# Extra ordering steps in the layer-norm statistics and the key-masking code, with two scratch columns and a removed tail wait

A Trainium2 kernel in raw Bass, reviewed for correctness before it was run.

## The reference

~~~python
import numpy as np
import jax
import jax.numpy as jnp
def _softmax(x, axis=-1):
    return jax.nn.softmax(x, axis=axis)
def _gelu(x):
    return jax.nn.gelu(x, approximate=True)
def _silu(x):
    return jax.nn.silu(x)
def _sigmoid(x):
    return jax.nn.sigmoid(x)
def _layernorm(x, axis=-1, eps=1e-05):
    m = jnp.mean(x, axis=axis, keepdims=True)
    v = jnp.var(x, axis=axis, keepdims=True)
    return (x - m) / jnp.sqrt(v + eps)
def _scatter_add(tgt, idx, src, axis=0):
    return tgt.at[idx].add(src)
def _segment_sum(src, seg, n):
    return jax.ops.segment_sum(src, seg, n)
kernel_name = 'mk_macaron_d2_jaxref_r8_4c7148'
def setup_inputs(seed: int=0):
    np.random.seed(seed)
    _w = jnp.asarray
    def _L0_attn_setup():
        import jax, jax.numpy as jnp
        import numpy as np
        B, L, D = (2, 256, 128)
        H, HD = (16, 64)
        LD = 32
        key = jax.random.key(seed)
        ks = jax.random.split(key, 6)
        s = lambda fan_in: 1.0 / np.sqrt(fan_in)
        x_bld = jax.random.normal(ks[0], (B, L, D), dtype=jnp.float32)
        Wq = jax.random.normal(ks[1], (D, H, HD), dtype=jnp.float32) * s(D)
        Wkv_down = jax.random.normal(ks[2], (D, LD), dtype=jnp.float32) * s(D)
        Wk_up = jax.random.normal(ks[3], (LD, H, HD), dtype=jnp.float32) * s(LD)
        Wv_up = jax.random.normal(ks[4], (LD, H, HD), dtype=jnp.float32) * s(LD)
        Wout = jax.random.normal(ks[5], (H, HD, D), dtype=jnp.float32) * s(H * HD)
        return {'x_bld': x_bld, 'Wq': Wq, 'Wkv_down': Wkv_down, 'Wk_up': Wk_up, 'Wv_up': Wv_up, 'Wout': Wout}
    _L0_attn_in = _L0_attn_setup()
    def _L0_ffn_setup():
        import jax, jax.numpy as jnp
        import numpy as np
        HIDDEN = 128
        INTER = 512
        key = jax.random.key(seed)
        k1, k2, k3, k4, k5 = jax.random.split(key, 5)
        hidden_states = jax.random.normal(k1, (4, 256, HIDDEN), dtype=jnp.float32)
        W1 = jax.random.normal(k2, (HIDDEN, INTER), dtype=jnp.float32) * (1.0 / np.sqrt(HIDDEN))
        b1 = jax.random.normal(k3, (INTER,), dtype=jnp.float32) * 0.02
        W2 = jax.random.normal(k4, (INTER, HIDDEN), dtype=jnp.float32) * (1.0 / np.sqrt(INTER))
        b2 = jax.random.normal(k5, (HIDDEN,), dtype=jnp.float32) * 0.02
        return {'hidden_states': hidden_states, 'W1': W1, 'b1': b1, 'W2': W2, 'b2': b2}
    _L0_ffn_in = _L0_ffn_setup()
    def _L1_attn_setup():
        import jax, jax.numpy as jnp
        import numpy as np
        import math
        N_HEAD = 16
        HEAD_QKV = 128
        WM_DECAY_LENGTH = 256
        WM_DECAY_RATE = 1.0
        WM_ECHOIC = 16
        def decay_weight_matrix(n):
            dl = WM_DECAY_LENGTH - WM_ECHOIC + 1
            nums = jnp.linspace(0.0, 1.0, dl)
            decay_values = 1.0 - jnp.power(nums, 1.0 / (np.e * WM_DECAY_RATE))
            decay_values = jnp.concatenate([jnp.ones(WM_ECHOIC - 1), decay_values])
            decay_values = decay_values[:n]
            idx = jnp.arange(n)[:, None] - jnp.arange(n)[None, :]
            mat = decay_values[jnp.clip(idx, 0, n - 1)]
            return jnp.tril(mat).astype(jnp.float32)
        key = jax.random.key(seed)
        k1, k2, k3 = jax.random.split(key, 3)
        B, T, C = (2, 256, 128)
        x = jax.random.normal(k1, (B, T, C), dtype=jnp.float32)
        W_attn = jax.random.normal(k2, (C, 3 * HEAD_QKV), dtype=jnp.float32) * (1.0 / math.sqrt(C))
        W_proj = jax.random.normal(k3, (HEAD_QKV, C), dtype=jnp.float32) * (1.0 / math.sqrt(HEAD_QKV))
        return {'x': x, 'W_attn': W_attn, 'W_proj': W_proj}
    _L1_attn_in = _L1_attn_setup()
    def _L1_ffn_setup():
        import jax, jax.numpy as jnp
        import numpy as np
        BLOCK = 16
        _GRID = jnp.array([0.0, 0.5, 1.0, 1.5, 2.0, 3.0, 4.0, 6.0], dtype=jnp.float32)
        _MID = jnp.array([0.25, 0.75, 1.25, 1.75, 2.5, 3.5, 5.0], dtype=jnp.float32)
        def fp4_quant_dequant(x):
            shape = x.shape
            xb = x.reshape(shape[:-1] + (shape[-1] // BLOCK, BLOCK))
            scale = jnp.max(jnp.abs(xb), axis=-1, keepdims=True) / 6.0
            scale = jnp.maximum(scale, jnp.float32(1e-12))
            xn = xb / scale
            idx = jnp.searchsorted(_MID, jnp.abs(xn))
            q = _GRID[idx] * jnp.sign(xn) * scale
            return q.reshape(shape)
        def fp4_linear(x, w):
            xq = fp4_quant_dequant(x)
            wq = fp4_quant_dequant(w)
            return jnp.einsum('bsk,nk->bsn', xq, wq)
        key = jax.random.key(seed)
        k1, k2, k3, k4 = jax.random.split(key, 4)
        H, I = (128, 352)
        x = jax.random.normal(k1, (4, 512, H), dtype=jnp.float32)
        w_gate = jax.random.normal(k2, (I, H), dtype=jnp.float32) * 0.02
        w_up = jax.random.normal(k3, (I, H), dtype=jnp.float32) * 0.02
        w_down = jax.random.normal(k4, (H, I), dtype=jnp.float32) * 0.02
        return {'x': x, 'w_gate': w_gate, 'w_up': w_up, 'w_down': w_down}
    _L1_ffn_in = _L1_ffn_setup()
    _d = {'L0_attn_x_bld': _L0_attn_in['x_bld'], 'L0_attn_Wq': _L0_attn_in['Wq'], 'L0_attn_Wkv_down': _L0_attn_in['Wkv_down'], 'L0_attn_Wk_up': _L0_attn_in['Wk_up'], 'L0_attn_Wv_up': _L0_attn_in['Wv_up'], 'L0_attn_Wout': _L0_attn_in['Wout'], 'L0_ffn_W1': _L0_ffn_in['W1'], 'L0_ffn_b1': _L0_ffn_in['b1'], 'L0_ffn_W2': _L0_ffn_in['W2'], 'L0_ffn_b2': _L0_ffn_in['b2'], 'L1_attn_W_attn': _L1_attn_in['W_attn'], 'L1_attn_W_proj': _L1_attn_in['W_proj'], 'L1_ffn_w_gate': _L1_ffn_in['w_gate'], 'L1_ffn_w_up': _L1_ffn_in['w_up'], 'L1_ffn_w_down': _L1_ffn_in['w_down']}
    _x0 = _d['L0_attn_x_bld']
    _d['L0_attn_x_bld'] = jax.random.normal(jax.random.fold_in(jax.random.key(seed), 1), (8, 512, 128), dtype=_x0.dtype)
    del _x0
    return _d
def reference(L0_attn_x_bld, L0_attn_Wq, L0_attn_Wkv_down, L0_attn_Wk_up, L0_attn_Wv_up, L0_attn_Wout, L0_ffn_W1, L0_ffn_b1, L0_ffn_W2, L0_ffn_b2, L1_attn_W_attn, L1_attn_W_proj, L1_ffn_w_gate, L1_ffn_w_up, L1_ffn_w_down):
    def _L0_attn_ref(x_bld, Wq, Wkv_down, Wk_up, Wv_up, Wout):
        import jax, jax.numpy as jnp
        import numpy as np
        B, L, D = (2, 256, 128)
        H, HD = (16, 64)
        LD = 32
        q_blhd = jnp.einsum('bld,dhk->blhk', x_bld, Wq)
        latent_bll = jnp.einsum('bld,dc->blc', x_bld, Wkv_down)
        k_blhd = jnp.einsum('blc,chk->blhk', latent_bll, Wk_up)
        v_blhd = jnp.einsum('blc,chk->blhk', latent_bll, Wv_up)
        attn = jnp.einsum('bqhd,bkhd->bhqk', q_blhd, k_blhd) / jnp.sqrt(jnp.asarray(HD, dtype=x_bld.dtype))
        l = x_bld.shape[1]
        mask = (jnp.arange(l)[None, :] <= jnp.arange(l)[:, None])[None, None]
        neg_inf = jnp.finfo(attn.dtype).min
        attn = jax.nn.softmax(jnp.where(mask, attn, neg_inf), axis=-1)
        y_blhd = jnp.einsum('bhqk,bkhd->bqhd', attn, v_blhd)
        return jnp.einsum('bqhd,hdo->bqo', y_blhd, Wout)
    def _L0_ffn_ref(hidden_states, W1, b1, W2, b2):
        import jax, jax.numpy as jnp
        import numpy as np
        HIDDEN = 128
        INTER = 512
        h = jax.nn.relu(jnp.einsum('bsh,hi->bsi', hidden_states, W1) + b1)
        return jnp.einsum('bsi,ih->bsh', h, W2) + b2
    def _L1_attn_ref(x, W_attn, W_proj):
        import jax, jax.numpy as jnp
        import numpy as np
        import math
        N_HEAD = 16
        HEAD_QKV = 128
        WM_DECAY_LENGTH = 256
        WM_DECAY_RATE = 1.0
        WM_ECHOIC = 16
        def decay_weight_matrix(n):
            dl = WM_DECAY_LENGTH - WM_ECHOIC + 1
            nums = jnp.linspace(0.0, 1.0, dl)
            decay_values = 1.0 - jnp.power(nums, 1.0 / (np.e * WM_DECAY_RATE))
            decay_values = jnp.concatenate([jnp.ones(WM_ECHOIC - 1), decay_values])
            decay_values = decay_values[:n]
            idx = jnp.arange(n)[:, None] - jnp.arange(n)[None, :]
            mat = decay_values[jnp.clip(idx, 0, n - 1)]
            return jnp.tril(mat).astype(jnp.float32)
        B, T, C = x.shape
        hd = HEAD_QKV // N_HEAD
        qkv = x @ W_attn
        q, k, v = jnp.split(qkv, 3, axis=-1)
        q = q.reshape(B, T, N_HEAD, hd).transpose(0, 2, 1, 3)
        k = k.reshape(B, T, N_HEAD, hd).transpose(0, 2, 1, 3)
        v = v.reshape(B, T, N_HEAD, hd).transpose(0, 2, 1, 3)
        att = jnp.einsum('bhqd,bhkd->bhqk', q, k) * (1.0 / math.sqrt(hd))
        causal = jnp.tril(jnp.ones((T, T), dtype=bool))
        att = jnp.where(causal, att, -jnp.inf)
        att = jax.nn.softmax(att, axis=-1)
        att = att * decay_weight_matrix(T)
        y = jnp.einsum('bhqk,bhkd->bhqd', att, v)
        y = y.transpose(0, 2, 1, 3).reshape(B, T, HEAD_QKV)
        return y @ W_proj
    def _L1_ffn_ref(x, w_gate, w_up, w_down):
        import jax, jax.numpy as jnp
        import numpy as np
        BLOCK = 16
        _GRID = jnp.array([0.0, 0.5, 1.0, 1.5, 2.0, 3.0, 4.0, 6.0], dtype=jnp.float32)
        _MID = jnp.array([0.25, 0.75, 1.25, 1.75, 2.5, 3.5, 5.0], dtype=jnp.float32)
        def fp4_quant_dequant(x):
            shape = x.shape
            xb = x.reshape(shape[:-1] + (shape[-1] // BLOCK, BLOCK))
            scale = jnp.max(jnp.abs(xb), axis=-1, keepdims=True) / 6.0
            scale = jnp.maximum(scale, jnp.float32(1e-12))
            xn = xb / scale
            idx = jnp.searchsorted(_MID, jnp.abs(xn))
            q = _GRID[idx] * jnp.sign(xn) * scale
            return q.reshape(shape)
        def fp4_linear(x, w):
            xq = fp4_quant_dequant(x)
            wq = fp4_quant_dequant(w)
            return jnp.einsum('bsk,nk->bsn', xq, wq)
        gate = fp4_linear(x, w_gate)
        y = fp4_linear(x, w_up)
        h = jax.nn.silu(gate) * y
        return fp4_linear(h, w_down)
    x = L0_attn_x_bld
    x = x + 0.5 * _L0_ffn_ref(_layernorm(x, axis=-1), L0_ffn_W1, L0_ffn_b1, L0_ffn_W2, L0_ffn_b2)
    x = x + _L0_attn_ref(_layernorm(x, axis=-1), L0_attn_Wq, L0_attn_Wkv_down, L0_attn_Wk_up, L0_attn_Wv_up, L0_attn_Wout)
    x = x + 0.5 * _L0_ffn_ref(_layernorm(x, axis=-1), L0_ffn_W1, L0_ffn_b1, L0_ffn_W2, L0_ffn_b2)
    x = x + 0.5 * _L1_ffn_ref(_layernorm(x, axis=-1), L1_ffn_w_gate, L1_ffn_w_up, L1_ffn_w_down)
    x = x + _L1_attn_ref(_layernorm(x, axis=-1), L1_attn_W_attn, L1_attn_W_proj)
    x = x + 0.5 * _L1_ffn_ref(_layernorm(x, axis=-1), L1_ffn_w_gate, L1_ffn_w_up, L1_ffn_w_down)
    return x
_drawn_inputs = setup_inputs
def setup_inputs(seed=0):
    import zlib
    import numpy as np
    out = dict(_drawn_inputs(seed))
    spreads = {}
    factors = {'L0_ffn_b1': 4.997,
     'L0_ffn_b2': 3.195,
     'L1_ffn_w_gate': 7.394,
     'L1_ffn_w_up': 7.296,
     'L1_ffn_w_down': 7.356}
    for name, (base, spread) in spreads.items():
        noise = np.random.default_rng([zlib.crc32(name.encode()), seed]).standard_normal(out[name].shape)
        drawn = base * np.exp(spread * noise) if base else spread * noise
        out[name] = jnp.asarray(drawn.astype(out[name].dtype))
    for name, factor in factors.items():
        out[name] = (out[name] * factor).astype(out[name].dtype)
    return out
~~~

## The kernel before

This version passed the check below.

Parts that the change does not touch are left out, as marked.

~~~python
from contextlib import ExitStack
from types import SimpleNamespace
import numpy as np
import concourse.bass as bass
from concourse import mybir
F32 = mybir.dt.float32
F32R = mybir.dt.float32r
BF16 = mybir.dt.bfloat16
U32 = mybir.dt.uint32
ALU = mybir.AluOpType
ACT = mybir.ActivationFunctionType
AX = mybir.AxisListType.X
P = 128
B, L, D = 8, 512, 128
T = L // P
INTER = 512
C1 = INTER // P
H = 16
G = 4
NG = H // G
LD, HD = 32, 64
HD2 = 8
FI = 352
FT = (FI + P - 1) // P
FR = FI - (FT - 1) * P
BLK = 16
EPS = 1e-5
NEG = -1e30
ROWS = 96
UNITS = 10
PCOL = (0, 512, 1024, 896)
PW = 1280
NAT_PIECES = (((0, 3, 0),), ((0, 0, 0), (0, 2, 128)), ((1, 3, 0),), ((1, 0, 0), (1, 2, 128)),
              ((0, 1, 0), (1, 1, 256)))
MAIN_PIECES = (((0, 0, 0),), ((1, 0, 0),), ((0, 1, 0), (0, 3, 384)), ((1, 1, 0), (1, 3, 384)),
               ((0, 2, 0), (1, 2, 256)))
MAGIC = 1.5 * 2.0 ** 22
SCALE_STEPS = 6
WCOLS = 2 * FT * P + FI
def decay_table():
    length, echoic = 256, 16
    nums = np.linspace(0.0, 1.0, length - echoic + 1, dtype=np.float32)
    curve = (np.float32(1) - np.power(nums, np.float32(1.0 / np.e))).astype(np.float32)
    curve = np.concatenate([np.ones(echoic - 1, np.float32), curve])
    table = np.zeros((P, PW), np.float32)
    for j in range(T):
        dist = np.arange(L - P * j)[None, :] - np.arange(P)[:, None]
        table[:, PCOL[j]:PCOL[j] + L - P * j] = np.where(
            dist >= 0, curve[np.clip(dist, 0, curve.size - 1)], 0)
    return table
FIRST = SimpleNamespace(cur=True, prev=False, next=True)
MID = SimpleNamespace(cur=True, prev=True, next=True)
LAST = SimpleNamespace(cur=True, prev=True, next=False)
DRAIN = SimpleNamespace(cur=False, prev=True, next=False)
def target(kind, b, par, g, lag):
    s = g - lag
    if 0 <= s < NG:
        return (b, par, s) if kind.cur else None
    if s < 0:
        return (b - 1, 1 - par, s + NG) if kind.prev else None
    return (b + 1, 1 - par, s - NG) if kind.next else None
def for_batches(eng, body):
    body(0, 0, FIRST)
    with eng.Fori(0, B // 2 - 1) as i:
        body(i * 2 + 1, 1, MID)
        body(i * 2 + 2, 0, MID)
    body(B - 1, 1, LAST)
    body(B, 0, DRAIN)
def wait(eng, sem, count):
    if not (isinstance(count, int) and count <= 0):
        eng.wait_ge(sem, count)
def ln_stats(dve, k, s, b):
    if k.x_ready[s.layer] is not None:
        dve.wait_ge(k.x_ready[s.layer], b + 1)
    for t in range(T):
        last = dve.bn_stats(k.stats[:, t, :], k.x[:, b, t, :])
    last.then_inc(s.stat, 1)
    dve.wait_ge(s.stat, b + 1)
    for t in range(T):
        last = dve.bn_aggr(k.mv[:, t, :], k.stats[:, t, :])
    last.then_inc(s.aggr, 1)
    dve.wait_ge(s.aggr, b + 1)
    dve.tensor_scalar(k.ve[:, :], k.mv[:, :, 1], EPS, None, ALU.add).then_inc(s.ve, 1)
def ln_rstd(pool, k, s, b):
    pool.wait_ge(s.ve, b + 1)
    pool.tensor_tensor(k.rstd[:, :], k.ve[:, :], k.half_neg[:, :], ALU.pow).then_inc(s.rstd, 1)
def ln_apply(dve, k, s, b, free):
    dve.wait_ge(s.rstd, b + 1)
    wait(dve, free, b)
    for t in range(T):
        last = dve.tensor_scalar(k.nrm[:, t, :], k.x[:, b, t, :], k.mv[:, t, 0:1],
                                 k.rstd[:, t:t + 1], ALU.subtract, ALU.mult)
    last.then_inc(s.n, 1)
def ln_start(dve, k, s):
    ln_stats(dve, k, s, 0)
    ln_apply(dve, k, s, 0, s.tr)
def turn_tiles(pe, k, dst, src):
    for t in range(T):
        last = pe.transpose(dst[:, t * P:(t + 1) * P], src[:, t, :], k.ident[:, :])
    return last
def mlp_tensor(pe, k, s):
    def turn(b):
        pe.wait_ge(s.n, b + 1)
        wait(pe, s.nT, b)
        turn_tiles(pe, k, k.bank[4], k.nrm).then_inc(s.tr, 1)
    def body(b, more):
        pe.wait_ge(s.nT, b + 1)
        for c in range(C1):
            wait(pe, s.h, b * C1 + (c - 1))
            pe.matmul(k.bank[c % 2][:, :], k.w1[:, c * P:(c + 1) * P], k.nT[:, :],
                      start=True, stop=True).then_inc(s.hp, 1)
        if more:
            turn(b + 1)
        pe.wait_ge(s.h, b * C1 + C1)
        wait(pe, s.res, b)
        for t in range(T):
            for c in range(C1):
                last = pe.matmul(k.bank[5][:, t * P:(t + 1) * P], k.hT[:, c, t * P:(t + 1) * P],
                                 k.w2[:, c, :], start=(c == 0), stop=(c == C1 - 1))
        last.then_inc(s.y, 1)
    turn(0)
    body(0, True)
# ... lines 123 to 141 left out
def mlp_vector(dve, k, s, aside=None):
    def body(b, more):
# ... lines 144 to 148 left out
        xs = k.x[:, b, :, :].rearrange("p t d -> p (t d)")
        dve.scalar_tensor_tensor(xs, k.bank[5][:, :], 0.5, xs, ALU.mult, ALU.add).then_inc(s.res, 1)
    body(0, True)
    if aside is not None:
# ... lines 153 to 170 left out
def att_tensor(pe, k, s, latent):
# ... lines 172 to 235 left out
    def sums(b, par, g, j):
# ... lines 237 to 240 left out
        for h in range(G):
            last = pe.matmul(k.bank[5][h * 32:(h + 1) * 32, j * P:], k.dsel[:, g, :],
                             k.probs[:, g % 2, h, PCOL[j]:PCOL[j] + L - j * P],
                             start=(g == 0 and j == 0), stop=(g == NG - 1 and j == T - 1))
        if g == NG - 1 and j == T - 1:
            last.then_inc(s.den, 1)
    def values(b, par, g, j):
# ... lines 248 to 316 left out
    def body(b, par, kind):
# ... lines 318 to 321 left out
        for g in range(NG):
            lag = [target(kind, b, par, g, n) for n in range(5)]
            for u in range(UNITS):
                if lag[0]:
                    natural(*lag[0], u)
                if u == 2 and lag[1]:
                    maxima(*lag[1])
                if lag[2]:
                    main(*lag[2], u)
                if u % 2 == 1 and u < 2 * T:
                    if lag[3]:
                        sums(*lag[3], u // 2)
                    if lag[pv_lag]:
                        values(*lag[pv_lag], u // 2)
            if g == 2 and kind.next:
                turn(b + 1)
            if g == 3 and kind.next:
                batch_keys(b + 1, 1 - par)
            ahead = target(kind, b, par, g, -2)
            if ahead:
                project(*ahead)
            if g == 3 and kind.prev:
                output(b - 1, 1 - par)
    turn(0)
# ... lines 346 to 349 left out
def att_scalar(act, k, s, latent):
# ... lines 351 to 365 left out
    def exps(b, par, g, u):
        n = 4 * UNITS * b + (UNITS * g + u)
        if u == 0 and not latent:
            wait(act, s.dc, NG * b + (g - 1))
            wait(act, s.dd, NG * b + (g - 1))
# ... lines 371 to 394 left out
    def body(b, par, kind):
        turn_of[0] = 0
        for g in range(NG):
            lag = [target(kind, b, par, g, n) for n in range(5)]
            for u in range(UNITS):
                if lag[2]:
                    exps(*lag[2], u)
                if u == 3 and lag[1]:
                    maxima(*lag[1])
            if lag[pv_lag]:
                pb, pp, pg = lag[pv_lag]
                act.wait_ge(s.pv, NG * pb + (pg + 1))
                act.activation(k.yT[:, pp, pg, :], k.bank[4][:, :], ACT.Copy).then_inc(s.yt, 1)
            if g == 2 and kind.prev:
                act.wait_ge(s.den, b)
                wait(act, s.rd, NG * b - NG)
                act.activation(k.den_sb[:, :], k.bank[5][:, :], ACT.Copy).then_inc(s.dsb, 1)
            if g == 2 and kind.next:
                bank = spare()
                act.wait_ge(s.tr, b + 2)
                act.activation(k.nT[:, :], bank[:, :], ACT.Copy).then_inc(s.nT, 1)
            if g == 3 and kind.next:
                batch_keys(b + 1, 1 - par)
            ahead = target(kind, b, par, g, -2)
# ... lines 419 to 440 left out
def att_vector(dve, k, s, latent):
# ... lines 442 to 488 left out
    def body(b, par, kind):
        turn_of[0] = 0
        for g in range(NG):
            if target(kind, b, par, g, 1):
                spare()
            for u in range(UNITS):
                if kind.cur:
                    top(b, par, g, u)
                if g == 3 and kind.prev and u % 2 == 1 and u < 2 * NG:
                    c = (u // 2) * P
                    dve.wait_ge(s.dsb, b)
                    wait(dve, s.bc, NG * b - NG)
                    dve.reciprocal(k.rden[:, c:c + P], k.den_sb[:, c:c + P]).then_inc(s.rd, 1)
                dec = None if latent else target(kind, b, par, g, 3)
                if u == 4 and dec:
                    decay(dve, k, s, dec, G - 1, G, s.dd)
            if kind.cur:
                split_top(b, par, g)
            if g == 0 and kind.next:
                ln_stats(dve, k, s, b + 1)
            if g == 1 and kind.next:
                ln_apply(dve, k, s, b + 1, s.tr)
            if g == 2 and kind.next:
                spare()
            if g == 3 and kind.next:
                batch_keys(b + 1, 1 - par)
            ahead = target(kind, b, par, g, -2)
            if ahead:
                project(*ahead)
            if g == 3 and kind.prev:
                for gg in range(NG):
                    bank = spare()
                    dve.wait_ge(s.bc, NG * b - NG + (gg + 1))
                    dve.wait_ge(s.yt, NG * b - NG + (gg + 1))
                    y = k.yT[:, 1 - par, gg, :]
                    dve.tensor_tensor(y, y, bank[:, :], ALU.mult).then_inc(s.yn, 1)
                bank = spare()
                dve.wait_ge(s.out, b)
                xs = k.x[:, b - 1, :, :].rearrange("p t d -> p (t d)")
                dve.tensor_tensor(xs, bank[:, :], xs, ALU.add).then_inc(s.res, 1)
    spare()
    batch_keys(0, 0)
    project(0, 0, 0)
    project(0, 0, 1)
    for_batches(dve, body)
def decay(eng, k, s, at, h0, h1, done):
    b, par, g = at
    eng.wait_ge(s.ex, 4 * UNITS * b + UNITS * (g + 1))
    wait(eng, s.pv, NG * b + (g - 1))
    for h in range(h0, h1):
        for c0, c1 in ((0, 384), (512, PW)):
            last = eng.tensor_tensor(k.pdec[:, g % 2, h, c0:c1], k.probs[:, g % 2, h, c0:c1],
                                     k.decay[:, c0:c1], ALU.mult)
    last.then_inc(done, 1)
def att_gpsimd(pool, k, s, latent):
    def mask_keys(b, par, g):
        pool.wait_ge(s.kl, NG * b + (g + 1))
        for j in range(G):
            last = pool.tensor_scalar(k.stack[0:ROWS, G * g + j, :],
                                      k.kst[0:ROWS, g % 2, :].bitcast(F32),
                                      k.hmask[0:ROWS, j:j + 1], 1.0, ALU.mult, ALU.mult)
        last.then_inc(s.kz, 1)
    def body(b, par, kind):
        for g in range(NG):
            if g == 1 and kind.next:
                ln_rstd(pool, k, s, b + 1)
            if not latent:
                dec = target(kind, b, par, g, 3)
                if dec:
                    decay(pool, k, s, dec, 0, G - 1, s.dc)
                ahead = target(kind, b, par, g, -2)
                if ahead:
                    mask_keys(*ahead)
    ln_rstd(pool, k, s, 0)
    if not latent:
        mask_keys(0, 0, 0)
        mask_keys(0, 0, 1)
    for_batches(pool, body)
def att_sync(sp, k, s):
    def project(b, par, g):
        c, heads = 2 * (g % 2), slice(G * g, G * g + G)
        sp.wait_ge(s.qh, NG * b + (g + 1))
        for r in (0, 64):
            sp.dma_start(k.stack[r:r + LD, heads, :].bitcast(F32), k.qpair[:, c, :].bitcast(F32))\
              .then_inc(s.qst[g % 2], 16)
        sp.wait_ge(s.ql, NG * b + (g + 1))
        sp.dma_start(k.stack[32:64, heads, :].bitcast(F32), k.qpair[:, c + 1, :].bitcast(F32))\
          .then_inc(s.qst[g % 2], 16)
    def body(b, par, kind):
        for g in range(NG):
            rows = target(kind, b, par, g, 1)
            if rows:
                rb, _, rg = rows
                sp.wait_ge(s.mr, NG * rb + (rg + 1))
                sp.dma_start(k.stack[ROWS:ROWS + 2, G * rg:G * rg + G, :].bitcast(F32),
                             k.mrow[:, rg % 2, :].bitcast(F32)).then_inc(s.mst[rg % 2], 16)
            ahead = target(kind, b, par, g, -2)
            if ahead:
                project(*ahead)
    project(0, 0, 0)
    project(0, 0, 1)
    for_batches(sp, body)
def units_of(more):
    return ((0, 1, None, 2, 3) if more else (0, 1, 2, 3))
# ... lines 593 to 664 left out
def fp4_vector(dve, k, s):
    def quantise(unit, src, q):
# ... lines 667 to 669 left out
        dve.wait_ge(s.dq, n + 1)
        dve.tensor_scalar(q.scale, q.scale, 1.0 / 6.0, 1e-12, ALU.mult, ALU.max).then_inc(s.dq, 1)
        dve.wait_ge(s.dq, n + 2)
        dve.reciprocal(q.inv, q.scale).then_inc(s.dq, 1)
        dve.wait_ge(s.dq, n + 3)
        dve.tensor_tensor(q.xn, src, q.inv.unsqueeze(2).to_broadcast([P, nb, BLK]), ALU.mult)\
           .then_inc(s.dq, 1)
        dve.wait_ge(s.dq, n + 4)
        dve.tensor_scalar(q.mg.bitcast(U32), q.xn.bitcast(U32), 0x7F800000, None, ALU.bitwise_and)\
           .then_inc(s.dq, 1)
        dve.wait_ge(s.dq, n + 5)
        dve.tensor_scalar(q.mg, q.mg, 1.0, MAGIC, ALU.max, ALU.mult).then_inc(s.dq, 1)
    def tile(b, t, more):
        dve.wait_ge(s.sg, T * b + (t + 1))
        dve.tensor_tensor(k.h[:, t % 2, :], k.sg[:, t % 2, :], k.bank[2 * (t % 2) + 1][:, 0:FI],
                          ALU.mult).then_inc(s.hm, 1)
        dve.wait_ge(s.hm, T * b + (t + 1))
        unit = unit_of(b, t, more)
        behind = 3 if more and t >= 2 else 2
        wait(dve, s.pq, 3 * (unit - behind + 1))
        quantise(unit, k.h[:, t % 2, :].rearrange("p (n c) -> p n c", c=BLK), k.hquant[t % 2])
# ... lines 691 to 694 left out
    def residual(b):
        dve.wait_ge(s.dn, T * b + T)
        xs = k.x[:, b, :, :].rearrange("p t d -> p (t d)")
        dve.scalar_tensor_tensor(xs, k.bank[6][:, :], 0.5, xs, ALU.mult, ALU.add).then_inc(s.res, 1)
    def body(b, more, first=False):
        if more:
# ... lines 701 to 717 left out
def fp4_gpsimd(pool, k, s):
    def round_to_grid(unit, q, out):
# ... lines 720 to 722 left out
        pool.tensor_tensor(q.xn, q.xn, q.mg, ALU.add).then_inc(s.pq, 1)
        pool.wait_ge(s.pq, n + 1)
        pool.tensor_tensor(q.xn, q.xn, q.mg, ALU.subtract).then_inc(s.pq, 1)
        pool.wait_ge(s.pq, n + 2)
        pool.tensor_tensor(out, q.xn, q.scale.unsqueeze(2).to_broadcast([P, nb, BLK]), ALU.mult)\
            .then_inc(s.pq, 1)
    def tile(b, t, more):
        wait(pool, s.ht, T * b + (t - 1))
        round_to_grid(unit_of(b, t, more), k.hquant[t % 2],
                      k.hq[:, t % 2, :].rearrange("p (n c) -> p n c", c=BLK))
    def norm(b, unit):
        wait(pool, s.tr, b)
        round_to_grid(unit, k.xquant, k.xq[:, :, :].rearrange("p t (n c) -> p (t n) c", c=BLK))
    def body(b, more):
        if more:
            ln_rstd(pool, k, s, b + 1)
        tile(b, 0, more)
        tile(b, 1, more)
        if more:
            norm(b + 1, 5 * b + 3)
        tile(b, 2, more)
        tile(b, 3, more)
    ln_rstd(pool, k, s, 0)
    norm(0, 0)
    body(0, True)
    with pool.Fori(1, B - 1) as b:
        body(b, True)
    body(B - 1, False)
def build(nc, a, layers=6):
    ctx = ExitStack()
    with ctx:
        k = SimpleNamespace()
        def sb(name, shape, dt=F32):
            return ctx.enter_context(nc.sbuf_tensor(name, shape, dt))
        def sem(name):
            return ctx.enter_context(nc.semaphore(name))
        k.bank = [ctx.enter_context(nc.psum_tensor(f"bank{i}", [P, 512], F32)) for i in range(8)]
        k.x = sb("x", [P, B, T, D])
        k.ident = sb("ident", [P, P])
        k.ident_b = sb("ident_b", [P, P], BF16)
        k.mask_q = sb("mask_q", [P, P], BF16)
        k.mask_k = sb("mask_k", [P, P], BF16)
        k.half_neg = sb("half_neg", [P, T])
        k.w1 = sb("w1", [P, INTER])
        k.w2 = sb("w2", [P, C1, D])
        k.b1 = sb("b1", [P, C1])
        k.b2 = sb("b2", [P, D])
        k.wkv = sb("wkv", [P, 3, LD])
        k.wqk = sb("wqk", [P, NG, LD, G])
        k.wvo = sb("wvo", [P, NG, D])
        k.dsel = sb("dsel", [P, NG, LD])
        k.bsel = sb("bsel", [P, NG, P])
        k.wq5 = sb("wq5", [P, NG, 3, 32])
        k.wk5 = sb("wk5", [P, NG, 3, 32])
        k.wv5 = sb("wv5", [P, D])
        k.wp5 = sb("wp5", [P, NG, D])
        k.hmask = sb("hmask", [P, G])
        k.wgu = sb("wgu", [P, 2, FI])
        k.wdn = sb("wdn", [P, FT, D])
        k.decay = sb("decay", [P, PW])
        k.stats = sb("stats", [P, T, 6])
        k.mv = sb("mv", [P, T, 2])
        k.ve = sb("ve", [P, T])
        k.rstd = sb("rstd", [P, T])
        k.nrm = sb("nrm", [P, T, D])
        k.nT = sb("nT", [P, L])
        k.stack = sb("stack", [ROWS + 2 * G, H, L], F32R)
        k.qpair = sb("qpair", [P, 4, L], F32R)
        k.kst = sb("kst", [P, 2, L], F32R)
        k.latn = sb("latn", [P, 2, T, LD])
        k.v5 = sb("v5", [P, 2, T, D + 32 - HD2])
        k.nmax = sb("nmax", [P, 2, T, G])
        k.mm = sb("mm", [P, T, ROWS + 2 * G])
        k.mrow = sb("mrow", [2 * G, 2, L], F32R)
        k.yT = sb("yT", [P, 2, NG, L])
        k.den_sb = sb("den_sb", [P, L])
        k.rden = sb("rden", [P, L])
        k.probs = sb("probs", [P, 2, G, PW])
        k.arena = sb("arena", [P, 2 * G * PW])
        k.pdec = k.arena[:, :].rearrange("p (a h c) -> p a h c", a=2, h=G)
        def cutter(flat):
            at = [0]
            def cut(*shape):
                n = int(np.prod(shape))
                v = flat[:, at[0]:at[0] + n]
                at[0] += n
                if len(shape) == 2:
# ... lines 810 to 814 left out
        cut = cutter(k.arena)
        k.hT = cut(C1, L)
        k.sg, k.h, k.hq = cut(2, FI), cut(2, FI), cut(2, FI)
        k.hqT = cut(2, FT, P)
        k.xq = cut(T, D)
        def quant_buffers(n):
            nb = n // BLK
            return SimpleNamespace(
                scale=cut(nb), inv=cut(nb), xn=cut(n).rearrange("p (n c) -> p n c", c=BLK),
                mg=cut(n).rearrange("p (n c) -> p n c", c=BLK))
        k.hquant = [quant_buffers(FI), quant_buffers(FI)]
        k.xquant = quant_buffers(T * D)
        flat = k.probs[:, :, :, :].rearrange("p a h c -> p (a h c)")
        cut = cutter(flat)
        wq_raw, wk_raw, wv_raw = cut(H * HD), cut(H * HD), cut(H * HD)
        wout = cut(H // 2, D)
        wqT, wkT, wvT = cut(H // 2, P), cut(H // 2, LD), cut(H // 2, LD)
        pat = flat[:, 0:G * L].rearrange("p (h t) -> p h t", h=G)
        cut = cutter(k.yT[:, :, :, :].rearrange("p a g t -> p (a g t)"))
        wattn, hm4 = cut(3 * D), cut(4, G)
        w4 = sb("w4", [P, WCOLS])
        cut = cutter(k.arena[:, 6 * 1024:])
        wn, wc1, wc2 = cut(WCOLS), cut(WCOLS), cut(WCOLS)
        wscale, winv = cut(WCOLS // BLK), cut(WCOLS // BLK)
        ln = "stat aggr ve rstd n tr nT res "
        names = {"mlp": ln + "hp h xb y",
                 "att": ln + "q qh ql nat mx nm hi mt mr main ex pv yt den dsb rd bc yn out "
                             "kh kl ln kz pk vp v dc dd",
                 "fp4": ln + "pq dq gu sg hm ht hT dn"}
        S = []
        for i, kind in enumerate(("mlp", "att", "mlp", "fp4", "att", "fp4")[:layers]):
            s = SimpleNamespace(layer=i, **{n: sem(f"l{i}_{n}") for n in names[kind].split()})
            if i == 1:
                s.qst = [sem(f"l{i}_qst{j}") for j in range(2)]
                s.mst = [sem(f"l{i}_mst{j}") for j in range(2)]
            S.append(s)
        k.x_ready = [None] + [s.res for s in S[:-1]]
        ld_x0, ld_x, ld_mlp, ld_att, ld_w4, ld_l4 = (
            sem(n) for n in ("ld_x0", "ld_x", "ld_mlp", "ld_att", "ld_w4", "ld_l4"))
        zeroed, made, picked, by_pool, placed, hmade = (
            sem(n) for n in ("zeroed", "made", "picked", "by_pool", "placed", "hmade"))
        pe_w, act_w, dve_w, w4q, w4t = (sem(n) for n in ("pe_w", "act_w", "dve_w", "w4q", "w4t"))
        stored = sem("stored")
        block = ctx.enter_context(nc.Block())
        x_dram = a["L0_attn_x_bld"].rearrange("b (t p) d -> b p t d", p=P)
        out_dram = a["out"].rearrange("b (t p) d -> b p t d", p=P)
        @block.sync
        def _(sp):
            def load(dst, src, done):
                sp.dma_start(dst, src).then_inc(done, 16)
            load(k.x[:, 0, :, :], x_dram[0], ld_x0)
            load(k.w1[:, :], a["L0_ffn_W1"], ld_mlp)
            sp.dma_start(k.b1[:, :], a["L0_ffn_b1"].rearrange("(c p) -> p c", p=P),
                         allow_slow_non_contiguous=True).then_inc(ld_mlp, 16)
            load(k.w2[:, :, :], a["L0_ffn_W2"].rearrange("(c p) n -> p c n", p=P), ld_mlp)
            load(k.b2[:, :], a["L0_ffn_b2"].rearrange("(o n) -> o n", o=1).to_broadcast([P, D]), ld_mlp)
            for b in range(1, B):
                load(k.x[:, b, :, :], x_dram[b], ld_x)
            load(wq_raw, a["L0_attn_Wq"].rearrange("d h e -> d (h e)"), ld_att)
            load(wk_raw[0:LD, :], a["L0_attn_Wk_up"].rearrange("c h e -> c (h e)"), ld_att)
            load(wv_raw[0:LD, :], a["L0_attn_Wv_up"].rearrange("c h e -> c (h e)"), ld_att)
            for half in range(2):
                load(wout[half * HD:(half + 1) * HD, :, :],
                     a["L0_attn_Wout"].rearrange("(n s) e o -> s e n o", s=2)[half], ld_att)
            for i in range(3):
                load(k.wkv[:, i, :], a["L0_attn_Wkv_down"], ld_att)
            sp.wait_ge(zeroed, 1)
            gate = w4[:, 0:FT * P].rearrange("p (c n) -> p c n", c=FT)
            up = w4[:, FT * P:2 * FT * P].rearrange("p (c n) -> p c n", c=FT)
            for w, n in ((gate, "L1_ffn_w_gate"), (up, "L1_ffn_w_up")):
                load(w[:, 0:FT - 1, :], a[n][0:(FT - 1) * P, :].rearrange("(c p) n -> p c n", p=P), ld_w4)
                load(w[0:FR, FT - 1, :], a[n][(FT - 1) * P:FI, :], ld_w4)
            load(w4[:, 2 * FT * P:], a["L1_ffn_w_down"], ld_w4)
            load(wattn, a["L1_attn_W_attn"], ld_l4)
            load(k.wv5[:, :], a["L1_attn_W_attn"][:, 2 * D:], ld_l4)
            load(k.decay[:, :], a["decay"], ld_l4)
            for h in range(H):
                load(k.wp5[(h % G) * 32:(h % G) * 32 + HD2, h // G, :],
                     a["L1_attn_W_proj"][h * HD2:(h + 1) * HD2, :], ld_l4)
            if layers > 1:
                att_sync(sp, k, S[1])
            if layers > 4:
                sp.wait_ge(made, 2)
                for g in range(NG):
                    sp.dma_start(k.stack[ROWS:ROWS + 2 * G, G * g:G * g + G, :].bitcast(F32),
                                 pat[0:2 * G, :, :]).then_inc(placed, 16)
            for b in range(B):
                sp.wait_ge(S[-1].res, b + 1)
                sp.dma_start(out_dram[b], k.x[:, b, :, :]).then_inc(stored, 16)
            sp.wait_ge(stored, 16 * B)
            if layers < 6:
                for q, n in ((ld_l4, 3 + H), (ld_att, 8), (ld_w4, 5)):
                    sp.wait_ge(q, 16 * n)
        @block.gpsimd
        def _(pool):
            pool.memset(k.half_neg[:, :], -0.5)
            pool.memset(k.ident[:, :], 0.0)
            pool.memset(k.ident_b[:, :], 0.0)
            pool.memset(k.mask_q[:, :], 0.0)
            pool.memset(k.mask_k[:, :], 0.0)
            pool.memset(k.bsel[:, :, :], 0.0)
            pool.memset(k.dsel[:, :, :], 0.0)
            pool.memset(k.wp5[:, :, :], 0.0)
            pool.memset(hm4, 1.0)
            pool.memset(k.v5[:, :, :, :], 0.0)
            pool.memset(k.mm[:, :, :], 0.0)
            pool.memset(k.kst[:, :, :].bitcast(F32), 1.0)
            pool.memset(w4[:, :], 0.0).then_inc(zeroed, 1)
            pool.wait_ge(zeroed, 1)
            pool.affine_select(out=k.ident[:, :], in_=k.ident[:, :], compare_op=ALU.not_equal, fill=1.0,
                               base=0, pattern=[[-1, P]], channel_multiplier=1).then_inc(made, 1)
            def selectors():
                pool.affine_select(out=k.ident_b[:, :], in_=k.ident_b[:, :], compare_op=ALU.not_equal,
                                   fill=1.0, base=0, pattern=[[-1, P]], channel_multiplier=1)\
                    .then_inc(picked, 1)
                pool.affine_select(out=k.mask_q[:, :], in_=k.mask_q[:, :], compare_op=ALU.is_ge,
                                   fill=NEG, base=0, pattern=[[-1, P]], channel_multiplier=1)\
                    .then_inc(picked, 1)
                pool.affine_select(out=k.mask_k[:, :], in_=k.mask_k[:, :], compare_op=ALU.is_ge,
                                   fill=NEG, base=0, pattern=[[1, P]], channel_multiplier=-1)\
                    .then_inc(picked, 1)
                sel = k.bsel[:, :, :].rearrange("p g (h c) -> p g h c", h=G)
                pool.affine_select(out=sel, in_=sel, compare_op=ALU.not_equal, fill=1.0, base=0,
                                   pattern=[[-1, NG], [-32, G], [0, LD]], channel_multiplier=1)\
                    .then_inc(picked, 1)
                for g in range(NG):
                    pool.memset(k.dsel[:, g, g:g + 1], 1.0).then_inc(picked, 1)
                pool.memset(k.dsel[:, :, G:], 1.0).then_inc(picked, 1)
                pool.affine_select(out=hm4, in_=hm4, compare_op=ALU.is_ge, fill=0.0, base=0,
                                   pattern=[[-32, 4], [-HD2, G]], channel_multiplier=1)\
                    .then_inc(by_pool, 1)
                pool.wait_ge(by_pool, 1)
                pool.affine_select(out=hm4, in_=hm4, compare_op=ALU.is_ge, fill=0.0, base=HD2 - 1,
                                   pattern=[[32, 4], [HD2, G]], channel_multiplier=-1)\
                    .then_inc(by_pool, 1)
                pool.wait_ge(ld_mlp, 64)
                pool.tensor_scalar(k.b2[:, :], k.b2[:, :], 0.5, 1.0, ALU.mult, ALU.mult)\
                    .then_inc(by_pool, 1)
                pool.wait_ge(by_pool, 3)
            mlp_gpsimd(pool, k, S[0], selectors)
            if layers > 1:
                att_gpsimd(pool, k, S[1], True)
            if layers > 2:
                pool.wait_ge(S[1].res, B)
                pool.memset(pat[0:2 * G, :, :], 0.0).then_inc(by_pool, 1)
# ... lines 960 to 965 left out
                mlp_gpsimd(pool, k, S[2])
            if layers > 3:
                fp4_gpsimd(pool, k, S[3])
            if layers > 4:
                pool.wait_ge(S[3].res, B)
                pool.memset(k.pdec[:, :, :, 384:512], 0.0).then_inc(by_pool, 1)
                att_gpsimd(pool, k, S[4], False)
            if layers > 5:
                pool.wait_ge(S[4].res, B)
                fp4_gpsimd(pool, k, S[5])
        @block.scalar
        def _(act):
            act.wait_ge(ld_mlp, 64)
            mlp_scalar(act, k, S[0])
            if layers > 1:
                act.wait_ge(pe_w, 1)
                for i in range(2):
# ... lines 983 to 986 left out
                act.activation(wvT.rearrange("p n c -> p (n c)"), k.bank[2][:, 256:512], ACT.Copy)\
                   .then_inc(act_w, 1)
                act.wait_ge(ld_l4, 16 * (3 + H))
                for i in range(3):
                    act.activation(k.wq5[:, :, i, :], wattn[:, 0:D].rearrange("p (g c) -> p g c", g=NG),
# ... lines 992 to 1003 left out
                att_scalar(act, k, S[1], True)
            if layers > 2:
                mlp_scalar(act, k, S[2])
            if layers > 3:
                act.wait_ge(w4t, 1)
                for i in range(2):
# ... lines 1010 to 1013 left out
                fp4_scalar(act, k, S[3])
            if layers > 4:
                att_scalar(act, k, S[4], False)
            if layers > 5:
                fp4_scalar(act, k, S[5])
        @block.vector
        def _(dve):
# ... lines 1021 to 1025 left out
            def quantise_weights():
                dve.wait_ge(ld_w4, 80)
                v = w4[:, :].rearrange("p (n c) -> p n c", c=BLK)
                nb = WCOLS // BLK
                w_n = wn.rearrange("p (n c) -> p n c", c=BLK)
                link(dve.tensor_reduce(wscale, v, AX, ALU.max, apply_absolute_value=True))
                link(dve.tensor_scalar(wscale, wscale, 1.0 / 6.0, 1e-12, ALU.mult, ALU.max))
                link(dve.reciprocal(winv, wscale))
                link(dve.tensor_tensor(w_n, v, winv.unsqueeze(2).to_broadcast([P, nb, BLK]), ALU.mult))
                dve.tensor_scalar(w4[:, :], wn, 0.0, 2.0, ALU.is_ge, ALU.mult)
                link(dve.tensor_scalar(wn.bitcast(U32), wn.bitcast(U32), 0x7FFFFFFF, None, ALU.bitwise_and))
                dve.tensor_scalar(wc1, wn, 0.25, None, ALU.is_gt)
# ... lines 1038 to 1040 left out
                link(dve.scalar_tensor_tensor(wc2, wn, 3.5, wc2, ALU.is_gt, ALU.add))
                link(dve.tensor_scalar(wn, wn, 5.0, 2.0, ALU.is_gt, ALU.mult))
                link(dve.scalar_tensor_tensor(wc1, wc1, 0.5, wc2, ALU.mult, ALU.add))
                link(dve.tensor_tensor(wc1, wc1, wn, ALU.add))
                link(dve.scalar_tensor_tensor(wc1, w4[:, :], 1.0, wc1, ALU.subtract, ALU.mult))
                dve.tensor_tensor(v, wc1.rearrange("p (n c) -> p n c", c=BLK),
                                  wscale.unsqueeze(2).to_broadcast([P, nb, BLK]), ALU.mult)\
                   .then_inc(w4q, 1)
                dve.wait_ge(by_pool, 2)
                dve.tensor_reduce(k.hmask[:, :], hm4.rearrange("p a h -> p h a"), AX, ALU.max)\
                   .then_inc(hmade, 1)
            dve.wait_ge(ld_x0, 16)
            ln_start(dve, k, S[0])
            dve.wait_ge(ld_x, 16 * (B - 1))
            mlp_vector(dve, k, S[0], quantise_weights)
            if layers > 1:
                ln_start(dve, k, S[1])
                att_vector(dve, k, S[1], True)
            if layers > 2:
                ln_start(dve, k, S[2])
                mlp_vector(dve, k, S[2])
            if layers > 3:
                ln_start(dve, k, S[3])
                fp4_vector(dve, k, S[3])
            if layers > 4:
                ln_start(dve, k, S[4])
                att_vector(dve, k, S[4], False)
            if layers > 5:
                ln_start(dve, k, S[5])
                fp4_vector(dve, k, S[5])
        @block.tensor
        def _(pe):
            pe.wait_ge(made, 1)
            pe.wait_ge(ld_mlp, 64)
            mlp_tensor(pe, k, S[0])
            if layers > 1:
                pe.wait_ge(S[0].res, B)
                pe.wait_ge(ld_att, 16 * 8)
                pe.wait_ge(picked, 5 + NG)
                for n in range(H // 2):
# ... lines 1081 to 1100 left out
                att_tensor(pe, k, S[1], True)
            if layers > 2:
                pe.wait_ge(S[1].res, B)
                mlp_tensor(pe, k, S[2])
            if layers > 3:
                pe.wait_ge(S[2].res, B)
                pe.wait_ge(w4q, 1)
# ... lines 1108 to 1118 left out
                fp4_tensor(pe, k, S[3])
            if layers > 4:
                pe.wait_ge(S[3].res, B)
                pe.wait_ge(placed, 64)
                att_tensor(pe, k, S[4], False)
            if layers > 5:
                pe.wait_ge(S[4].res, B)
                fp4_tensor(pe, k, S[5])
_INS = ['L0_attn_x_bld', 'L0_attn_Wq', 'L0_attn_Wkv_down', 'L0_attn_Wk_up', 'L0_attn_Wv_up',
        'L0_attn_Wout', 'L0_ffn_W1', 'L0_ffn_b1', 'L0_ffn_W2', 'L0_ffn_b2', 'L1_attn_W_attn',
        'L1_attn_W_proj', 'L1_ffn_w_gate', 'L1_ffn_w_up', 'L1_ffn_w_down']
def kernel(**inputs):
# ... lines 1131 to 1135 left out
    for name in _INS:
        arr = _np.ascontiguousarray(inputs[name])
        arrays[f"in_{name}"] = arr
        aps[name] = nc.dram_tensor(f"in_{name}", arr.shape, F32, kind="ExternalInput").ap()
    arrays["in_decay"] = decay_table()
    aps["decay"] = nc.dram_tensor("in_decay", (P, PW), F32, kind="ExternalInput").ap()
    aps["out"] = nc.dram_tensor("out_x", (B, L, D), F32, kind="ExternalOutput").ap()
# ... lines 1143 to 1146 left out
~~~

## The change

The change makes two consumer sequences more conservative. In `ln_stats` a small Vector memset is placed between the wait on the statistics and the `bn_aggr` instructions that read them. In `mask_keys` the Pool engine waits explicitly for the head mask and issues a small multiply before the masking instructions read the mask as a per-partition scalar. The tail waits that served only shortened builds with fewer than six layers are dropped.

~~~diff
--- before.py
+++ after.py
@@ -75,8 +75,9 @@
     for t in range(T):
         last = dve.bn_stats(k.stats[:, t, :], k.x[:, b, t, :])
     last.then_inc(s.stat, 1)
     dve.wait_ge(s.stat, b + 1)
+    dve.memset(k.gate_dve[:, :], 0.0)
     for t in range(T):
         last = dve.bn_aggr(k.mv[:, t, :], k.stats[:, t, :])
     last.then_inc(s.aggr, 1)
     dve.wait_ge(s.aggr, b + 1)
@@ -541,9 +542,13 @@
                                      k.decay[:, c0:c1], ALU.mult)
     last.then_inc(done, 1)
 def att_gpsimd(pool, k, s, latent):
     def mask_keys(b, par, g):
+        if isinstance(b, int) and b == 0:
+            pool.wait_ge(k.hmade, 1)
         pool.wait_ge(s.kl, NG * b + (g + 1))
+        pool.tensor_tensor(k.gate_pool[:, :], k.half_neg[:, 0:1], k.half_neg[:, 1:2],
+                           ALU.mult)
         for j in range(G):
             last = pool.tensor_scalar(k.stack[0:ROWS, G * g + j, :],
                                       k.kst[0:ROWS, g % 2, :].bitcast(F32),
                                       k.hmask[0:ROWS, j:j + 1], 1.0, ALU.mult, ALU.mult)
@@ -762,8 +767,10 @@
         k.ident_b = sb("ident_b", [P, P], BF16)
         k.mask_q = sb("mask_q", [P, P], BF16)
         k.mask_k = sb("mask_k", [P, P], BF16)
         k.half_neg = sb("half_neg", [P, T])
+        k.gate_dve = sb("gate_dve", [P, 1])
+        k.gate_pool = sb("gate_pool", [P, 1])
         k.w1 = sb("w1", [P, INTER])
         k.w2 = sb("w2", [P, C1, D])
         k.b1 = sb("b1", [P, C1])
         k.b2 = sb("b2", [P, D])
@@ -854,8 +861,9 @@
         zeroed, made, picked, by_pool, placed, hmade = (
             sem(n) for n in ("zeroed", "made", "picked", "by_pool", "placed", "hmade"))
         pe_w, act_w, dve_w, w4q, w4t = (sem(n) for n in ("pe_w", "act_w", "dve_w", "w4q", "w4t"))
         stored = sem("stored")
+        k.loaded, k.hmade = ld_x0, hmade
         block = ctx.enter_context(nc.Block())
         x_dram = a["L0_attn_x_bld"].rearrange("b (t p) d -> b p t d", p=P)
         out_dram = a["out"].rearrange("b (t p) d -> b p t d", p=P)
         @block.sync
@@ -901,11 +909,8 @@
             for b in range(B):
                 sp.wait_ge(S[-1].res, b + 1)
                 sp.dma_start(out_dram[b], k.x[:, b, :, :]).then_inc(stored, 16)
             sp.wait_ge(stored, 16 * B)
-            if layers < 6:
-                for q, n in ((ld_l4, 3 + H), (ld_att, 8), (ld_w4, 5)):
-                    sp.wait_ge(q, 16 * n)
         @block.gpsimd
         def _(pool):
             pool.memset(k.half_neg[:, :], -0.5)
             pool.memset(k.ident[:, :], 0.0)
~~~

## The check

The check is the build for the chip, then a run in the instruction-level simulator with its race detector on. The run must end, and the outputs must be finite and agree with the reference within bounds. The ways it can end:

A. it passes
B. a data race: two accesses to the same memory (SBUF, PSUM or DRAM) that nothing orders, a PSUM bank conflict among them
C. a semaphore race: a wait that different increments can meet, or an increment or clear that is not ordered with a wait and can change what the wait sees
D. deadlock or hang: instructions wait on each other for ever, whether the build finds the cycle, the simulator stops, or the run times out
E. NaN or inf turns up in an output or on the way
F. wrong values: finite, but they differ from the reference by more than the check allows
G. a read of memory that was never written or still holds another tile's data, or an access out of bounds
H. the build refuses the kernel: no space, an operand or instruction that the hardware rules do not allow, or a check of the builder such as low-precision accumulation
I. the chip stops the program with an error

## The review, before the run

**`gate_dve`.** Only the Vector engine touches it, and nothing reads it. The memset sits after `dve.wait_ge(s.stat, b + 1)` and before four `bn_aggr`, the last of which raises `s.aggr`. The engine then waits on `s.aggr`. The kernel already treats the last increment of a group as covering the earlier instructions of that group: four `bn_stats` share one increment. Each memset is therefore complete before the next one. The counts of `s.stat`, `s.aggr` and `s.ve` do not change, because the memset carries no increment. `bn_aggr` still follows the wait in the same stream, so its read of `k.stats` stays ordered.

**`gate_pool`.** Only Pool writes it, and nothing reads it. Its inputs are `k.half_neg[:, 0:1]` and `[:, 1:2]`, in bounds of `[P, T]` with T = 4. They are written by the first Pool memset, which `pool.wait_ge(zeroed, 1)` covers. Nothing writes `half_neg` later, and `ln_rstd` already reads it.

The doubtful point is write after write. `mask_keys(0, 0, 0)` and `mask_keys(0, 0, 1)` run back to back. The second waits for `s.kl` ≥ 2, which need not depend on the first call's `s.kz`, since `kst` has two halves. So two writes of `gate_pool` are ordered only by Pool's own queue. Both cover the same partitions, so each Q7 core overwrites only its own lanes, and both store 0.25. The stale-read hazard in the Trainium skill's GPSIMD Engine Reference needs a later instruction that reads what another core wrote, and there is none.

The kernel that passed already relies on same-engine order without a wait. `dve.tensor_scalar(w4[:, :], wn, ...)` reads `wn`, and the next instruction overwrites `wn` in place. That is write after read rather than write after write, so this spot deserves the least trust.

**`hmade`.** It has one increment, from the `tensor_reduce` into `k.hmask` inside `quantise_weights`. The new wait asks for 1, so no other increment can meet it. `mask_keys` runs only where `latent` is false, which is `S[4]`. By then Pool has passed `pool.wait_ge(S[3].res, B)`, and Vector produces that long after `quantise_weights`. The wait is already satisfied and cannot close a cycle.

The test `isinstance(b, int) and b == 0` is true for four calls: two at the start and groups 2 and 3 of `body(0, 0, FIRST)`. Inside `Fori` the index is an expression, so no extra wait is emitted there. `k.hmade` is assigned in `build` before any engine body runs. `k.loaded` is set and not used in the changed code.

**Counts in `mask_keys`.** `last` is still the fourth `tensor_scalar`, so `s.kz` rises once per group as before. `s.kl` is waited for with the same number.

**Removed tail wait.** It was under `if layers < 6`. With the default `layers=6` it was never emitted, so the full kernel loses nothing.

**SBUF space.** Summing the `sb` calls gives 212,432 bytes per partition before the change. The Trainium skill's SBUF page gives about 208 KiB usable, roughly 212,800 bytes, so about 400 bytes remain before padding.
- The additions need 8 bytes unpadded.
- At 32-byte padding the old small tensors add 80 and the new columns 64, for 212,576.
- At 64-byte padding the total is 212,864.

At 32-byte padding it still fits, although builder constants not visible here could take part of the margin.

**Operand rules.** fp32 memset on Vector and fp32 `tensor_tensor` on Pool are ordinary SBUF operations starting at partition 0. No PSUM operand is added, and any shift of later tensors stays a multiple of 4 bytes.

**Numerics.** No value used by the computation changes, so outputs should equal those of the version before.

Chances: A 0.86, B 0.05, C 0.01, D 0.01, E 0.005, F 0.015, G 0.01, H 0.035, I 0.005.

Forecast: A

## The result

The version failed with a data race.

~~~text
RaceCondition: Single-core race (core 0)
WRITE(gate_pool) without proper synchronization with prior op WRITE(gate_pool) which is Pool instruction #205, but this WRITE is only synchronized with Pool instructions through #204.
Prior Instruction I-602 :  PL TensorTensor wait:S[l4_kl]>=1 out=[dt.float32@gate_pool_set:[[1, 128], [1, 1]]] in=[dt.float32@half_neg_set:[[4, 128], [1, 1]], dt.float32@half_neg_set+1:[[4, 128], [1, 1]]] op=AluOpType.mult 
Current Instruction I-609 :  PL TensorTensor wait:S[l4_kl]>=2 out=[dt.float32@gate_pool_set:[[1, 128], [1, 1]]] in=[dt.float32@half_neg_set:[[4, 128], [1, 1]], dt.float32@half_neg_set+1:[[4, 128], [1, 1]]] op=AluOpType.mult 
~~~

## The repair

A later version passed the same check. Against the failing version:

~~~diff
--- before.py
+++ after.py
@@ -540,19 +540,19 @@
         for c0, c1 in ((0, 384), (512, PW)):
             last = eng.tensor_tensor(k.pdec[:, g % 2, h, c0:c1], k.probs[:, g % 2, h, c0:c1],
                                      k.decay[:, c0:c1], ALU.mult)
     last.then_inc(done, 1)
 def att_gpsimd(pool, k, s, latent):
     def mask_keys(b, par, g):
         if isinstance(b, int) and b == 0:
             pool.wait_ge(k.hmade, 1)
         pool.wait_ge(s.kl, NG * b + (g + 1))
-        pool.tensor_tensor(k.gate_pool[:, :], k.half_neg[:, 0:1], k.half_neg[:, 1:2],
+        pool.tensor_tensor(k.gate_pool[:, g:g + 1], k.half_neg[:, 0:1], k.half_neg[:, 1:2],
                            ALU.mult)
         for j in range(G):
             last = pool.tensor_scalar(k.stack[0:ROWS, G * g + j, :],
                                       k.kst[0:ROWS, g % 2, :].bitcast(F32),
                                       k.hmask[0:ROWS, j:j + 1], 1.0, ALU.mult, ALU.mult)
         last.then_inc(s.kz, 1)
     def body(b, par, kind):
         for g in range(NG):
             if g == 1 and kind.next:
@@ -763,19 +763,19 @@
             return ctx.enter_context(nc.semaphore(name))
         k.bank = [ctx.enter_context(nc.psum_tensor(f"bank{i}", [P, 512], F32)) for i in range(8)]
         k.x = sb("x", [P, B, T, D])
         k.ident = sb("ident", [P, P])
         k.ident_b = sb("ident_b", [P, P], BF16)
         k.mask_q = sb("mask_q", [P, P], BF16)
         k.mask_k = sb("mask_k", [P, P], BF16)
         k.half_neg = sb("half_neg", [P, T])
         k.gate_dve = sb("gate_dve", [P, 1])
-        k.gate_pool = sb("gate_pool", [P, 1])
+        k.gate_pool = sb("gate_pool", [P, NG])
         k.w1 = sb("w1", [P, INTER])
         k.w2 = sb("w2", [P, C1, D])
         k.b1 = sb("b1", [P, C1])
         k.b2 = sb("b2", [P, D])
         k.wkv = sb("wkv", [P, 3, LD])
         k.wqk = sb("wqk", [P, NG, LD, G])
         k.wvo = sb("wvo", [P, NG, D])
         k.dsel = sb("dsel", [P, NG, LD])
         k.bsel = sb("bsel", [P, NG, P])
~~~

## Which parts matter

Each of these was run through the same check:

- only the part of the repair at lines 549 to 549 (from `pool.tensor_tensor(k.gate_pool[:, :], k.half_neg[:, 0:1], k.half_neg[:`) of the failing version: was refused by the build ("IndexError: slice (Some(1), Some(2), None) for dimension 1 is out of range [0, 1] for [128, 1] /   line 913, in build: @block.gpsimd /   line 977, in _: att_gpsimd(pool, k, S[4], False)")
- only the part of the repair at lines 772 to 772 (from `k.gate_pool = sb("gate_pool", [P, 1])`) of the failing version: was refused by the build ("AssertionError: tensor_tensor free size mismatch: AP[0] has 4 elements per partition, AP[1] has 1 elements per partition /   line 913, in build: @block.gpsimd /   line 977, in _: att_gpsimd(pool, k, S[4], False)")

## Why

The fault is one scratch column that every call of `mask_keys` writes: `k.gate_pool = sb("gate_pool", [P, 1])` and `pool.tensor_tensor(k.gate_pool[:, :], k.half_neg[:, 0:1], k.half_neg[:, 1:2], ALU.mult)`. The instruction carries no `then_inc`. Any order between one call's write and the next must come from the waits that Pool passes between them; for the first two calls these are the waits at the head of the later call.

The message names the two calls. The wait in front of the write asks for `NG * b + (g + 1)`. With b = 0 this gives 1 for `mask_keys(0, 0, 0)` and 2 for `mask_keys(0, 0, 1)`, the two calls that stand before `for_batches(pool, body)`. These match `wait:S[l4_kl]>=1` on I-602 and `wait:S[l4_kl]>=2` on I-609.

1. The first call writes `gate_pool` as Pool instruction #205. It then issues four `tensor_scalar`, the last of which raises `s.kz`.
2. The second call waits for `l4_kl` ≥ 2 and writes the same column. Nothing on Pool waits for `s.kz`, or for a later effect of it, in between.
3. `k.kst` has two halves, chosen by `g % 2`. The projections of groups 0 and 1 can therefore both raise `s.kl` before the first call has raised `s.kz`.

So `s.kl` ≥ 2 proves Pool complete only to #204, as the checker says. #204 is probably the `pow` in `ln_rstd(pool, k, s, 0)`, the last Pool instruction other than a wait before #205 in the code and the source of `s.rstd`. The producers of `s.kl` are among the lines left out, so this and step 3 are inferred.

The message also shows that the checker does not accept Pool's queue order for two writes of the same bytes. A wait or an explicit drain must cover the earlier one.

The repair gives each group its own column: `k.gate_pool[:, g:g + 1]` in a tensor of `[P, NG]`. Neighbouring calls now write different bytes. A column is written again only four calls later, and the passing run shows that the checker finds that reuse ordered. The likely reason is that a `kst` half cannot be refilled before the earlier mask pass on it has raised `s.kz`. The lines that would show this are left out.

Both lines are needed. The index alone was refused with an `IndexError`, because column 1 does not exist in `[128, 1]`. The widening alone was refused with a free size mismatch, because `[:, :]` then has four elements against one. The repair removes the unordered overlap itself. No output depended on it, since nothing reads `gate_pool`.

The `hmade` wait, `gate_dve`, `k.loaded` and the removed tail wait have nothing to do with the failure; all of them stay in the version that passed. `gate_dve` is also a single shared column, but `dve.wait_ge(s.aggr, b + 1)` follows each memset and covers it before the next call.

Not settled: whether two columns would be enough, whether a semaphore on the gate write or dropping that write would pass, and which later pairs the checker would have reported. None of these was run.

## On a chip

Harm is unlikely here: both writes store −0.5 × −0.5 = 0.25 over the same partitions, and nothing reads the column, so the bytes should come out the same in either order. This rests on the code and on the Trainium skill's GPSIMD Engine Reference, by which each core handles its own 16 partitions and the measured stale data came from a read of another core's partitions. No chip run is shown.

## The review in hindsight

The review found the exact pair of writes. It said that `s.kl` ≥ 2 need not depend on the first call's `s.kz`, and wrote "two writes of `gate_pool` are ordered only by Pool's own queue". It also marked the spot as the one that deserves the least trust. It then gave B only 0.05.

The wrong step was to close the suspicion by the value: "both store 0.25", and no later instruction reads what another core wrote. That shows the overlap is harmless. The check asks whether anything orders the two accesses.

It then leaned on the `wn` precedent as acceptance of queue order, while noting that the precedent is write after read rather than write after write. That the checker would treat the two alike was assumed.

The code offered a contrast before any run. For `gate_dve` the review could name a semaphore wait after each write, `dve.wait_ge(s.aggr, b + 1)`. For `gate_pool` it could name none. The masking instructions of neighbouring calls write separate slices, `k.stack[0:ROWS, G * g + j, :]`, so they gave no support for overlapping writes without a wait.

## What to carry to other kernels

When a change adds a scratch output to a helper that is called repeatedly, name the semaphore wait or the explicit drain that proves the previous write complete before the next one. The run above shows that this race detector rejects two Pool writes of the same bytes when no wait or explicit drain between them covers the first, even when the values are equal and nobody reads them. If the helper's wait counts a producer that can run two steps ahead, that wait does not cover the helper's own last trip. Giving each group its own scratch slot passed here.
